# A change to a kernel

A Trainium2 kernel in raw Bass. Each change is traced through the code before it is run; then its result is given, and at the end why.

## The inputs

The reference program's inputs, by name, type and shape:

~~~text
r_x: float32 [1024, 2048]
ids: int32 [1024, 4]
tbl_0: float32 [10000, 4]
tbl_1: float32 [10000, 4]
tbl_2: float32 [1000000, 4]
tbl_3: float32 [1000, 4]
W_top1: float32 [2560, 512]
b_top1: float32 [512]
W_top2: float32 [512, 256]
b_top2: float32 [256]
W_top3: float32 [256, 1]
L0_rec_er_W1: float32 [2048, 2048]
L0_rec_er_b1: float32 [2048]
L0_rec_er_g1: float32 [2048]
L0_rec_er_be1: float32 [2048]
L0_rec_er_W2: float32 [2048, 2048]
L0_rec_er_b2: float32 [2048]
L0_rec_ei_W1: float32 [2048, 2048]
L0_rec_ei_b1: float32 [2048]
L0_rec_ei_g1: float32 [2048]
L0_rec_ei_be1: float32 [2048]
L0_rec_ei_W2: float32 [2048, 2048]
L0_rec_ei_b2: float32 [2048]
L0_rec_Wq_r: float32 [512, 512]
L0_rec_bq_r: float32 [512]
L0_rec_Wq_i: float32 [512, 512]
L0_rec_bq_i: float32 [512]
L0_rec_Wk_r: float32 [512, 512]
L0_rec_bk_r: float32 [512]
L0_rec_Wk_i: float32 [512, 512]
L0_rec_bk_i: float32 [512]
L0_rec_Wv_r: float32 [512, 512]
L0_rec_bv_r: float32 [512]
L0_rec_Wv_i: float32 [512, 512]
L0_rec_bv_i: float32 [512]
L0_rec_Wo_r: float32 [512, 512]
L0_rec_bo_r: float32 [512]
L0_rec_Wo_i: float32 [512, 512]
L0_rec_bo_i: float32 [512]
L0_rec_int_Wr: float32 [4, 512, 512]
L0_rec_int_Wi: float32 [4, 512, 512]
L0_rec_meas_Mr: float32 [512, 512]
L0_rec_meas_Mi: float32 [512, 512]
L0_rec_post_W: float32 [512, 512]
L0_rec_post_b: float32 [512]
L0_rec_post_g: float32 [512]
L0_rec_post_be: float32 [512]
~~~

## The kernel

This version passes the check below. Parts that the changes do not touch are left out, as marked.

~~~python
from contextlib import ExitStack
import numpy as np
import concourse.bass as bass
from concourse import mybir
F32 = mybir.dt.float32
F32R = mybir.dt.float32r
BF16 = mybir.dt.bfloat16
I32 = mybir.dt.int32
ALU = mybir.AluOpType
ACT = mybir.ActivationFunctionType
AX = mybir.AxisListType
P = 128
B = 1024
HID = 2048
D = 512
N = 4
HEADS = 8
HD = D // HEADS
KT = HID // P
KQ = 4
PIECES = KT // KQ
HALF = 512
LN_EPS = 1e-5
ENC_TILES = HID // P
TOP_TILES = D // P
L1_TILES = 2 * ENC_TILES + TOP_TILES
# ... lines 27 to 32 stand in the diff
(LATER_QKV, LATER_INT, LATER_MR, LATER_MI, LATER_POST, LATER_TOP1, LATER_TOP2, LATER_WO,
# ... lines 34 to 57 stand in the diff
        self.s_loaded = [sem(f"s_{c}_loaded") for c in "ri"]
# ... lines 59 to 87 stand in the diff
            return ctx.enter_context(nc.sbuf_tensor(name, shape, dt))
        self.strength = sb("strength", [P, ROW_TILES, N, N])
# ... lines 90 to 101 stand in the diff
            sems.append(ctx.enter_context(nc.semaphore(name)))
            return sems[-1]
        PLACES = 4
# ... lines 105 to 111 stand in the diff
            load_sb = buf("load_sb", [P, PLACES, B])
            with ExitStack() as statistics:
                shift, dev, dev_sum, dev_sq, mean_bc, rstd_bc = (
                    statistics.enter_context(nc.sbuf_tensor(name, [P, B], F32))
                    for name in ("shift", "dev", "dev_sum", "dev_sq", "mean_bc", "rstd_bc"))
            later = buf("later", [P, SPLIT_PLACES, 2, SPLIT_WIDTH], F32R)
            bias = buf("bias_cols", [P, ALL_TILES])
            ln_g = buf("ln_g", [P, 2 * ENC_TILES])
            ln_b = buf("ln_b", [P, 2 * ENC_TILES])
# ... lines 121 to 132 stand in the diff
        w_rounded = sem("w_rounded")
        w_split = sem("w_split")
        piece_used = sem("piece_used")
        loaded = [sem(f"loaded{j}") for j in range(PLACES)]
# ... lines 137 to 143 stand in the diff
        ln_step = sem("ln_step")
        part_means = sem("part_means")
# ... lines 146 to 165 left out
        def _(sp):
# ... lines 167 to 174 left out
            def load(source, j, before):
                if not (isinstance(before, int) and before == 0):
                    sp.wait_ge(load_used[j], before)
                sp.dma_start(load_sb[:, j, :], source).then_inc(loaded[j], 16)
# ... lines 179 to 247 left out
            def split(tile, first=False):
                for q in range(PIECES):
                    pool.wait_ge(w_loaded[q], 16 * (tile + 1))
                    if not first:
                        pool.wait_ge(piece_used, PIECES * (tile - 1) + q + 1)
                    pool.tensor_tensor(w[0][:, q, :], w_stage[:, q, :], zeros[:], ALU.add) \
                        .then_inc(w_rounded, 1)
                    pool.wait_ge(w_rounded, PIECES * tile + q + 1)
                    pool.tensor_tensor(w[1][:, q, :], w_stage[:, q, :], w[0][:, q, :].bitcast(F32),
                                       ALU.subtract).then_inc(w_split, 1)
# ... lines 258 to 408 left out
        def _(dve):
# ... lines 410 to 489 left out
            with dve.Fori(0, SPLITS // SPLIT_PLACES) as i:
                for c in range(SPLIT_PLACES):
                    dve.wait_ge(later_rounded, SPLIT_PLACES * i + c + 1)
                    dve.tensor_tensor(later[:, c, 1, :], load_sb[:, c, :], later[:, c, 0, :].bitcast(F32),
# ... lines 494 to 509 stand in the diff
        def sem(name):
# ... lines 511 to 533 stand in the diff
        bank_full = sem("bank_full")
# ... lines 535 to 545 left out
        same_row_set = sem("same_row_set")
# ... lines 547 to 553 stand in the diff
        FILLS = 4 * DK + 2 * SETS
# ... lines 555 to 561 stand in the diff
                sp.sem_inc(o_stored[j], 16)
            def store_o(tile):
                for h in range(HEADS):
                    sp.wait_ge(o_out, 2 + HEADS * tile + h + 1)
                    sp.dma_start(scr["o"][tile, h], o_sb[:, h % OUTS, :, :].rearrange("p n b -> p (n b)")) \
                        .then_inc(o_stored[h % OUTS], 16)
            with sp.Fori(0, ROW_TILES - 1) as tile:
                for c in range(2):
# ... lines 570 to 578 stand in the diff
            pool.memset(ident[:], 0.0).then_inc(consts_set, 1)
            pool.memset(spread_t[:], 0.0).then_inc(consts_set, 1)
# ... lines 581 to 587 stand in the diff
                        out=strength[:, tile, n, :], out_offset=None, in_=t[f"tbl_{n}"],
# ... lines 589 to 593 left out
        def _(pe):
            def fill_bank(tile, x, products):
                pe.wait_ge(bank_read, FILLS * tile + x + 1)
# ... lines 597 to 599 left out
                last.then_inc(bank_full, 1)
# ... lines 601 to 662 left out
            pe.sem_inc(bank_full, FILLS)
# ... lines 664 to 669 left out
        @block.scalar
# ... lines 671 to 677 stand in the diff
            def read_qk(tile, et, m):
                act.wait_ge(bank_full, FILLS * (tile + 1) + 4 * et + m + 1)
                if m == 0:
                    act.wait_ge(scores_done, HEADS * tile + 2 * et + 2)
                imag, par = m // 2, et % 2
                here = slice(imag * HD, (imag + 1) * HD)
# ... lines 684 to 703 left out
            def read_o(tile, h):
                act.wait_ge(o_done, 4 + HEADS * tile + h + 1)
                act.wait_ge(o_stored[h % OUTS], 16 * (HEADS // OUTS * tile + h // OUTS + 1))
                act.activation(o_sb[:, h % OUTS, :, :].rearrange("p n (g b) -> p g n b", b=GR),
                               ps_o[h % 2].rearrange("p (g n b) -> p g n b", n=N, b=GR), ACT.Identity,
                               bias=v_bias[:, h:h + 1]).then_inc(o_out, 1)
# ... lines 710 to 735 left out
        def _(dve):
# ... lines 737 to 792 left out
            def turn(tile, pair):
                dve.wait_ge(o_done, HEADS * tile + 2 * pair + 2)
# ... lines 795 to 800 left out
            def attend(tile, more):
                for h in range(HEADS):
                    keep_own_row(tile, h)
                magnitudes(tile)
# ... lines 805 to 810 stand in the diff
                    for pair in range(2 * half, 2 * half + 2):
# ... lines 812 to 814 left out
            split_s(0, 1)
# ... lines 816 to 823 stand in the diff
                      for part in ("hi", "lo")]
        self.stage = ctx.enter_context(nc.sbuf_tensor("int_stage", [P, 2, KH, 2, EH], F32))
        self.matrix_stage = self.stage[:].rearrange("p j k m e -> p (j k m e)")
        self.rounded = ctx.enter_context(nc.semaphore("int_rounded"))
        self.loaded = [ctx.enter_context(nc.semaphore(f"int_loaded{kh}")) for kh in range(2)]
        self.split = [ctx.enter_context(nc.semaphore(f"int_split{kh}")) for kh in range(2)]
        self.state_loaded = [ctx.enter_context(nc.semaphore(f"int_state_loaded{n}")) for n in range(N)]
        self.state_ready = ctx.enter_context(nc.semaphore("int_state_ready"))
    def load(self, eng, source, n, kh):
        if n:
            eng.wait_ge(self.split[kh], n)
        eng.dma_start(self.stage[:, kh, :, :, :].rearrange("p k m e -> p (k m e)"),
                      source[n, :, kh * KH * D:(kh + 1) * KH * D]).then_inc(self.loaded[kh], 16)
    def load_split(self, eng, later, n):
        for m in range(2):
            for x in range(2):
                eng.dma_start(self.parts[x][:, n, :, 1 + m, :].bitcast(F32),
                              later[LATER_INT + 2 * n + m, :, x * SPLIT_WIDTH:(x + 1) * SPLIT_WIDTH]
                              .rearrange("p (k e) -> p k e", k=DK)).then_inc(self.state_loaded[n], 16)
    def negate(self, act, n):
        act.wait_ge(self.state_loaded[n], 64)
        for x in range(2):
            last = act.activation(self.parts[x][:, n, :, 0, :], self.parts[x][:, n, :, 2, :].bitcast(F32),
                                  ACT.Copy, scale=-1.0)
        last.then_inc(self.state_ready, 1)
    def round(self, act, n):
        for kh in range(2):
            hi = self.parts[0][:, n, KH * kh:KH * (kh + 1), :, :]
            act.wait_ge(self.loaded[kh], 16 * (n + 1))
            act.activation(hi[:, :, 1:3, :], self.stage[:, kh, :, :, :], ACT.Copy)
            act.activation(hi[:, :, 0, :], self.stage[:, kh, :, 1, :], ACT.Copy, scale=-1.0) \
                .then_inc(self.rounded, 1)
    def low(self, eng, n, kh):
        hi, lo = (x[:, n, KH * kh:KH * (kh + 1), :, :] for x in self.parts)
        eng.wait_ge(self.rounded, 2 * n + kh + 1)
        eng.tensor_tensor(lo[:, :, 1:3, :], self.stage[:, kh, :, :, :], hi[:, :, 1:3, :].bitcast(F32),
                          ALU.subtract)
        eng.tensor_tensor(lo[:, :, 0, :], hi[:, :, 2, :].bitcast(F32), self.stage[:, kh, :, 1, :],
                          ALU.subtract).then_inc(self.split[kh], 1)
def load_later_matrix(eng, later, at, parts, done):
    for h in range(2):
        for x in range(2):
            eng.dma_start(parts[x][:, KH * h:KH * (h + 1), :].rearrange("p k e -> p (k e)").bitcast(F32),
                          later[at + h, :, x * SPLIT_WIDTH:(x + 1) * SPLIT_WIDTH]).then_inc(done, 16)
# ... lines 868 to 874 stand in the diff
        places = [x[:, at:at + self.PLACES * DK * D].rearrange("p (w k e) -> p w k e", w=self.PLACES, k=DK)
# ... lines 876 to 923 stand in the diff
            for kh in range(2):
                int_w.load(pool, t["int_w"], 0, kh)
            for n in range(N):
                for kh in range(2):
                    int_w.low(pool, n, kh)
                    if n + 1 < N:
# ... lines 930 to 945 stand in the diff
                    dve.wait_ge(attn_rounded, FILLS * tile + DK * c + et + 1)
# ... lines 947 to 955 stand in the diff
                    split_o(tile + 1, c)
# ... lines 957 to 959 left out
        def _(pe):
            pe.sem_inc(bank_read, FILLS)
            with pe.Fori(0, ROW_TILES) as tile:
                for c in range(2):
                    pe.wait_ge(wo_loaded[c], 64)
                    pe.wait_ge(o_split, 2 * tile + c + 1)
                    for et in range(DK):
                        pe.wait_ge(bank_read, FILLS * tile + DK * c + et + 1)
                        n = 0
# ... lines 969 to 975 stand in the diff
        @block.scalar
# ... lines 977 to 983 stand in the diff
                    for et in range(KH * kh, KH * (kh + 1)):
                        x = DK * c + et
                        act.wait_ge(bank_full, FILLS * (tile + 1) + x + 1)
                        act.activation(attn_sb[:, kh, 0, et % KH, :], banks[:, x, :], ACT.Identity,
                                       bias=wo_bias[:, c, et:et + 1]).then_inc(attn_rounded, 1)
                    act.wait_ge(attn_rounded, FILLS * tile + DK * c + KH * (kh + 1))
                    act.wait_ge(bank_read, FILLS * (tile + 1) + DK * c + KH * (kh + 1))
                    act.dma_start(scr["attn"][tile, c, kh],
                                  attn_sb[:, kh, :, :, :].rearrange("p a k x -> p (a k x)").bitcast(F32)) \
                        .then_inc(attn_stored[kh], 16)
            for n in range(N):
                for c in range(2):
                    project(n, c)
                int_w.round(act, n)
# ... lines 998 to 1050 stand in the diff
                  for i in range(2)]
        sup_t = [meas.sup_t,
                 [a[:].rearrange("p s a k x -> p (s a k x)")[:, i * 2 * DK * HALF:(i + 1) * 2 * DK * HALF]
                  .rearrange("p (c k x) -> p c k x", c=2, k=DK) for i in range(2)]]
        amp_t = [meas.amp, [x[:, 0, :, :] for x in sup_t[0]]]
        z_t = [[x[:, 1, :, :] for x in sup_t[0]], [x[:, 0, :, :] for x in sup_t[1]]]
        h1_t = [[x[:, 1, :, :] for x in sup_t[1]], meas.amp]
        h2 = y[:, 0:2, :]
        y_out = y_sum[0:1, :]
        TOP2_WIDTH = D // 2
        MR, MI, NEG_MI = meas.MR, meas.MI, meas.NEG_MI
# ... lines 1062 to 1068 stand in the diff
        ri_out = sem("ri_out")
        mag2_done = sem("mag2_done")
# ... lines 1071 to 1086 left out
        tiny_set = sem("tiny_set")
# ... lines 1088 to 1123 left out
        NORM_GROUPS = (slice(0, 4), slice(4, 6), slice(6, 7), slice(7, 8))
# ... lines 1125 to 1156 left out
        def rows(h):
            return slice(h * HALF, (h + 1) * HALF)
        block = ctx.enter_context(nc.Block())
        ROOT_SCALE = float(2 ** 15)
        COS_SCALE = 4.0 / ROOT_SCALE ** 2
        TINY = 1e-26
# ... lines 1163 to 1186 stand in the diff
                load_a(tile, tile)
                store(tile - BEHIND, tile - BEHIND, 0)
            for tile in range(BEHIND):
                load_a(tile + ROW_TILES, tile)
# ... lines 1191 to 1195 left out
            def stored(u):
                sp.wait_ge(sup_stored, 16 * (u + 2))
            def load_tile(tile):
                sp.dma_start(places[tile % 2], scr["sup"][tile].rearrange("c p e -> p c e")) \
# ... lines 1200 to 1249 left out
            sp.wait_ge(y_stored, 16)
        @block.gpsimd
# ... lines 1252 to 1263 stand in the diff
                pool.wait_ge(part_done, N * TURN + n + 1)
                int_w.load_split(pool, scr["later"], n)
        @block.tensor
        def _(pe):
            def chunk_of_state(u, j, x, n):
                c, kh = x // 2, x % 2
                cols = slice(1, 3) if c == 0 else slice(0, 2)
# ... lines 1271 to 1313 left out
            def turn(tile):
# ... lines 1315 to 1321 left out
                    pe.wait_ge(sup_split, at - 1)
                out_bank = turn_bank(tile)
# ... lines 1324 to 1330 stand in the diff
            turn(2)
            turn(3)
# ... lines 1333 to 1356 left out
            def measure(n, m):
                real, imag = ([x[:, c, :, :] for x in sup_t[n // DK]] for c in range(2))
                terms = [(m_real, real), (m_neg, imag)] if m else [(m_imag, real), (m_real, imag)]
# ... lines 1360 to 1422 left out
        def _(act):
            act.sem_inc(ri_out, 4)
# ... lines 1425 to 1430 stand in the diff
                act.activation(s_raw[:, j, :, :].rearrange("p i j -> p (i j)"), flat, ACT.Copy)
                act.activation(s_scaled[:, j, :, :].rearrange("p i j -> p (i j)"), flat, ACT.Copy,
                               scale=1.0 / COS_SCALE).then_inc(s_ready, 1)
            def read(u, j, pairs=range(2)):
                for pair in pairs:
                    states = slice(2 * pair, 2 * pair + 2)
                    act.wait_ge(part_done, N * u + 2 * (pair + 1))
# ... lines 1438 to 1444 left out
            def roots(u):
                act.wait_ge(mag2_done, u + 1)
                act.activation(root, mag2_flat, ACT.Abs_reciprocal_sqrt, scale=ROOT_SCALE ** 2,
                               bias=tiny[:]).then_inc(root_done, 1)
# ... lines 1449 to 1494 left out
            def square_tile(tile):
# ... lines 1496 to 1498 left out
                act.activation(unread[:], places[tile % 2].rearrange("p c e -> p (c e)"), ACT.Square,
                               accum_out=norm[:, tile:tile + 1]).then_inc(tile_squared, 1)
# ... lines 1501 to 1507 stand in the diff
                if tile < 2:
                    act.wait_ge(tile_loaded[tile % 2], 16 * 3)
                act.activation(places[tile % 2], places[tile % 2], ACT.Copy,
                               scale=norm[:, tile:tile + 1]).then_inc(scaled, 1)
# ... lines 1512 to 1520 left out
            def amp_root(n):
                part = m_sq[:, n % 2, 0, :]
# ... lines 1523 to 1539 left out
                act.dma_start(places[tile % 2], scr["sup"][tile].rearrange("c p e -> p c e")) \
# ... lines 1541 to 1646 left out
        def _(dve):
# ... lines 1648 to 1712 left out
            def iteration(u, j):
                products(u)
                magnitudes(u + 1)
                cosines(u)
# ... lines 1717 to 1722 stand in the diff
                for j in range(2):
# ... lines 1724 to 1730 left out
            def invert(group):
                dve.wait_ge(norm_done, group + 1)
                cols_of_group = norm[:, NORM_GROUPS[group]]
                dve.reciprocal(cols_of_group, cols_of_group).then_inc(inverted, 1)
            def low_tile(tile):
                dve.wait_ge(sup_rounded, at_turn(tile) + 1)
                hi, lo = turned_parts(tile)
# ... lines 1738 to 1856 left out
def build(nc, t, out):
    scr = {"u": nc.dram_tensor("u_scratch", [ALL_TILES, P, B], F32, kind="Internal").ap(),
           "h": nc.dram_tensor("h_scratch", [2 * ENC_TILES, P, B], F32, kind="Internal").ap()}
    scr["o"] = nc.dram_tensor("o_scratch", [ROW_TILES, HEADS, P, NB], F32, kind="Internal").ap()
    scr["attn"] = nc.dram_tensor("attn_scratch", [ROW_TILES, 2, 2, P, 2 * KH * NB], F32, kind="Internal").ap()
    scr["later"] = nc.dram_tensor("later_scratch", [SPLITS, P, 2 * SPLIT_WIDTH], F32, kind="Internal").ap()
# ... lines 1863 to 1878 stand in the diff
        return np.concatenate([v.reshape(-1, P).T for v in vectors], axis=1)
    def lhs_tiles(*mats):
        m = np.concatenate(mats, axis=1)
        return m.reshape(m.shape[0] // P, P, -1, P).transpose(2, 1, 0, 3).reshape(-1, P, m.shape[0])
# ... lines 1883 to 1886 left out
    int_w = np.stack([f[e + w].reshape(N, 2, EH, DK, P) for w in ("int_Wr", "int_Wi")]) \
        .transpose(2, 1, 5, 4, 0, 3)
    later = np.concatenate(
# ... lines 1890 to 1926 left out
~~~

## The check

Each version is built for the chip and then run in the instruction-level simulator with its race detector on. The run must end, and the outputs must be finite and agree with the reference within bounds. A version can fail by a data race, a semaphore race, a deadlock, NaN or inf, wrong values, a read of memory that it has not written, or a refusal by the build. The simulator fills memory that was never written with NaN and refuses most reads of bytes that still belong to an earlier tile.

## Change 1, to the kernel above

~~~diff
--- before.py
+++ after.py
@@ -27,6 +27,7 @@
 ALL_TILES = L1_TILES + 2 * ENC_TILES
 JOBS = 4
 PARTS = ((0, 0), (0, 1), (1, 0))
+PAIRS = ((0, 1), (0, 2), (0, 3), (1, 2), (1, 3), (2, 3))
 SPLIT_PLACES = 3
 SPLIT_PER_PAIR = 2 * SPLIT_PLACES
 SPLIT_WIDTH = 1024
@@ -34,24 +35,17 @@
  SPLITS) = 0, 12, 20, 22, 24, 26, 28, 29, 33
 SETS = 4
 GROUPS = 16
+GR = P // GROUPS
+TOKENS = 4 * GR
+SUBS = GROUPS // SETS
+NB = N * P
 ROW_TILES = B // P
 DK = D // P
-class AttentionInputs:
-    PLACE = (0, 4, 1, 5, 2, 3)
-    FREED_BY = (0, 0, 1, 1, 2, 3)
+KH = DK // 2
+EH = D // 2
+class Links:
+    O_PLACES = 4
     def __init__(self, ctx, nc):
-        def sb(name, shape, dt=F32):
-            return ctx.enter_context(nc.sbuf_tensor(name, shape, dt))
-        self.mats = sb("qkv", [P, 6, 2, DK, D], F32R)
-        self.q_cat = sb("q_cat", [P, 2, 2, GROUPS, P // GROUPS * N])
-        self.spread_t = sb("spread_t", [P, 2, 2, SETS, GROUPS // SETS, P // GROUPS * N])
-        si = [sb(f"si_{part}", [P, DK, SETS, P], F32R) for part in ("hi", "lo")]
-        self.k_both = sb("k_both", [P, 2, 2, 2, GROUPS, P // GROUPS * N])
-        self.v_sb = sb("v_sb", [P, SETS, HEADS, 2, HD])
-        self.s_stage = [sb(f"s{c}_stage", [P, DK, N, P]) for c in "ri"]
-        sr = [sb(f"sr_{part}", [P, DK, SETS, P], F32R) for part in ("hi", "lo")]
-        self.s = [sr, si]
-    def set_semaphores(self, ctx, nc):
         def sem(name):
             return ctx.enter_context(nc.semaphore(name))
         self.mat_loaded = [sem(f"mat_loaded{m}") for m in range(6)]
@@ -59,29 +53,90 @@
         self.s_rounded = sem("s_rounded")
         self.s_split = sem("s_split")
         self.u_stored = [sem(f"u_stored{j}") for j in range(2)]
+        self.o_stored = [sem(f"o_stored{j}") for j in range(self.O_PLACES)]
+        self.wo_loaded = [sem(f"wo_loaded{c}") for c in range(2)]
+        self.o_loaded = [sem(f"o_loaded{c}") for c in range(2)]
+        self.o_rounded = sem("o_rounded")
+        self.o_split = sem("o_split")
+        self.attn_stored = [sem(f"attn_stored{j}") for j in range(2)]
+        self.a_loaded = [sem(f"a_loaded{x}") for x in range(4)]
+class AttentionBuffers:
+    PLACE = (4, 5, 2, 3, 0, 1)
+    FREED_BY = (0, 1, 2, 3, 0, 1)
+    def __init__(self, ctx, nc, links):
+        def sb(name, shape, dt=F32):
+            return ctx.enter_context(nc.sbuf_tensor(name, shape, dt))
+        self.links = links
+        self.v_sb = sb("v_sb", [P, SETS, HEADS, 2, HD])
+        self.k_both = sb("k_both", [P, 2, 2, 2, GROUPS, TOKENS])
+        self.s_stage = [sb(f"s{c}_stage", [P, DK, N, P]) for c in "ri"]
+        sr = [sb(f"sr_{part}", [P, DK, SETS, P], F32R) for part in ("hi", "lo")]
+        self.q_cat = sb("q_cat", [P, 2, 2, GROUPS, TOKENS])
+        self.masked = sb("masked", [P, SETS, 2 * N, GR])
+        self.scores = sb("scores", [P, HEADS, SETS, 2, N])
+        self.mag = sb("mag", [P, HEADS * SETS, N])
+        self.top = sb("top", [P, HEADS * SETS])
+        self.total = sb("total", [P, HEADS * SETS])
+        self.same_row = sb("same_row", [P, GR])
+        self.mag_eps = sb("mag_eps", [P, 1])
+        sb("attention_gap", [P, 64])
+        self.mats = sb("qkv", [P, 6, 2, DK, D], F32R)
+        si = [sb(f"si_{part}", [P, DK, SETS, P], F32R) for part in ("hi", "lo")]
+        self.spread_t = sb("spread_t", [P, 2, 2, SETS, SUBS, TOKENS])
+        self.o_sb = sb("o_sb", [P, links.O_PLACES, N, P])
+        self.spread = sb("spread", [P, HEADS // 2, SETS, N, GR])
+        self.ident = sb("ident", [P, P])
+        self.s = [sr, si]
     def part(self, x, m):
         return self.mats[:, self.PLACE[m], x]
     def load_mat(self, eng, scr, m):
         load_later_matrix(eng, scr["later"], LATER_QKV + 2 * m, [self.part(x, m) for x in range(2)],
-                          self.mat_loaded[m])
+                          self.links.mat_loaded[m])
     def load_s(self, eng, scr, tile, c, ks=range(DK)):
         source = scr["u"][L1_TILES + ENC_TILES * c:L1_TILES + ENC_TILES * (c + 1)] \
             .rearrange("(n k) p (t b) -> t p k n b", k=DK, b=P)
         for k in ks:
-            eng.dma_start(self.s_stage[c][:, k, :, :], source[tile, :, k, :, :]).then_inc(self.s_loaded[c], 16)
+            eng.dma_start(self.s_stage[c][:, k, :, :], source[tile, :, k, :, :]) \
+                .then_inc(self.links.s_loaded[c], 16)
     def split_s(self, dve, tile, c):
-        GR = P // GROUPS
         for k in range(DK):
             stage_k = self.s_stage[c][:, k, :, :].rearrange("p n (g b) -> p g n b", b=GR)
             hi_k = self.s[c][0][:, k, :, :].rearrange("p s (u n b) -> p (s u) n b", n=N, b=GR)
-            dve.tensor_copy(hi_k, stage_k).then_inc(self.s_rounded, 1)
+            dve.tensor_copy(hi_k, stage_k).then_inc(self.links.s_rounded, 1)
         for k in range(DK):
             stage_k = self.s_stage[c][:, k, :, :].rearrange("p n (g b) -> p g n b", b=GR)
             hi_k = self.s[c][0][:, k, :, :].rearrange("p s (u n b) -> p (s u) n b", n=N, b=GR)
             lo_k = self.s[c][1][:, k, :, :].rearrange("p s (u n b) -> p (s u) n b", n=N, b=GR)
-            dve.wait_ge(self.s_rounded, DK * (2 * tile + c) + k + 1)
+            dve.wait_ge(self.links.s_rounded, DK * (2 * tile + c) + k + 1)
             last = dve.tensor_tensor(lo_k, stage_k, hi_k.bitcast(F32), ALU.subtract)
-        last.then_inc(self.s_split, 1)
+        last.then_inc(self.links.s_split, 1)
+class ProjectionBuffers:
+    def __init__(self, ctx, nc, links):
+        def sb(name, shape, dt=F32):
+            return ctx.enter_context(nc.sbuf_tensor(name, shape, dt))
+        self.links = links
+        sb("projection_gap", [P, (76864 + 2 * 16384 - 106496) // 4])
+        self.o_stage = sb("o_stage", [P, 2, DK, NB])
+        o_r = sb("o_r", [P, 2, DK, NB], F32R)
+        self.wo = sb("wo", [P, 2, 2, DK, D], F32R)
+        o_i = sb("o_i", [P, 2, DK, NB], F32R)
+        self.o = [o_r, o_i]
+        self.attn_sb = sb("attn_sb", [P, 2, 2, KH, NB], F32R)
+    def load_o(self, eng, scr, tile, c):
+        for a in range(2):
+            eng.dma_start(self.o_stage[a * HD:(a + 1) * HD, c, :, :],
+                          scr["o"][tile, a::2, c * HD:(c + 1) * HD, :].rearrange("k d x -> d k x")) \
+                .then_inc(self.links.o_loaded[c], 16)
+    def load_wo(self, eng, scr, c):
+        load_later_matrix(eng, scr["later"], LATER_WO + 2 * c, [self.wo[:, c, x] for x in range(2)],
+                          self.links.wo_loaded[c])
+    def split_o(self, dve, tile, c):
+        hi, lo = (self.o[c][:, x] for x in range(2))
+        dve.wait_ge(self.links.o_loaded[c], 32 * (tile + 1))
+        dve.tensor_copy(hi, self.o_stage[:, c, :, :]).then_inc(self.links.o_rounded, 1)
+        dve.wait_ge(self.links.o_rounded, 2 * tile + c + 1)
+        dve.tensor_tensor(lo, self.o_stage[:, c, :, :], hi.bitcast(F32), ALU.subtract) \
+            .then_inc(self.links.o_split, 1)
 class AttentionConstants:
     def __init__(self, ctx, nc):
         def sb(name, shape, dt=F32):
@@ -90,12 +145,14 @@
         self.qk_bias = sb("qk_bias", [P, 5, DK])
         self.v_bias = sb("v_bias", [P, HEADS])
         self.ids = sb("ids", [P, ROW_TILES, N], I32)
+        self.wo_bias = sb("wo_bias", [P, 2, DK])
         self.loaded = ctx.enter_context(nc.semaphore("a_consts_loaded"))
     def load(self, eng, t):
         eng.dma_start(self.qk_bias[:, 0:4, :], t["qk_bias"]).then_inc(self.loaded, 16)
         eng.dma_start(self.v_bias[:], t["v_bias"]).then_inc(self.loaded, 16)
         eng.dma_start(self.ids[:], t["ids"]).then_inc(self.loaded, 16)
-def encoders_phase(nc, t, scr, att_ctx, att_consts):
+        eng.dma_start(self.wo_bias[:], t["wo_bias"]).then_inc(self.loaded, 16)
+def encoders_phase(nc, t, scr, att_ctx, att_consts, links):
     with ExitStack() as ctx:
         sems = []
         def sem(name):
@@ -105,7 +162,6 @@
         with ExitStack() as buffers:
             def buf(name, shape, dt=F32):
                 return buffers.enter_context(nc.sbuf_tensor(name, shape, dt))
-            mov = [buf("mov_hi", [P, KT, B], F32R), buf("mov_lo", [P, KT, B], F32R)]
             w_stage = buf("w_stage", [P, PIECES, KQ * P])
             w = [buf("w_hi", [P, PIECES, KQ * P], F32R), buf("w_lo", [P, PIECES, KQ * P], F32R)]
             out_sb = buf("out_sb", [P, 2, B])
@@ -121,12 +177,12 @@
             averager = buf("averager", [P, P])
             eps = buf("eps", [P, 1])
             zeros = buf("zeros", [P, KQ * P])
+            mov = [buf("mov_hi", [P, KT, B], F32R), buf("mov_lo", [P, KT, B], F32R)]
         gelu_sb = load_sb[:, 2:4, :]
-        att = AttentionInputs(att_ctx, nc)
+        att = AttentionBuffers(att_ctx, nc, links)
         ps = ctx.enter_context(nc.psum_tensor("ps", [P, 2, B], F32))
         ps_mean = ctx.enter_context(nc.psum_tensor("ps_mean", [P, B], F32))
         ps_var = ctx.enter_context(nc.psum_tensor("ps_var", [P, B], F32))
-        att.set_semaphores(att_ctx, nc)
         consts_loaded = sem("consts_loaded")
         consts_set = sem("consts_set")
         w_loaded = [sem(f"w_loaded{q}") for q in range(PIECES)]
@@ -137,7 +193,7 @@
         load_used = [sem(f"load_used{j}") for j in range(PLACES)]
         hi_filled = sem("hi_filled")
         tile_out = sem("tile_out")
-        stored = att.u_stored
+        stored = links.u_stored
         centred = sem("centred")
         squared = sem("squared")
         tile_summed = sem("tile_summed")
@@ -494,16 +550,12 @@
                                       ALU.subtract).then_inc(later_split, 1)
             for c in range(SPLIT_PLACES):
                 dve.wait_ge(later_stored[c], 16 * (SPLITS // SPLIT_PLACES + 1))
-            dve.wait_ge(att.s_loaded[0], 16 * DK)
+            dve.wait_ge(links.s_loaded[0], 16 * DK)
             att.split_s(dve, 0, 0)
     return sorted(x.num for x in sems), att
-GR = P // GROUPS
-TOKENS = 4 * GR
-SUBS = GROUPS // SETS
-NB = N * P
 SCALE = float(HD) ** -0.5
 MAG_EPS = 1e-8
-def attention_phase(nc, t, scr, consts, att, used_sems):
+def attention_phase(nc, t, scr, consts, att, links, proj, used_sems):
     with ExitStack() as ctx:
         def sb(name, shape, dt=F32):
             return ctx.enter_context(nc.sbuf_tensor(name, shape, dt))
@@ -511,23 +563,15 @@
             return ctx.enter_context(nc.semaphore(name))
         strength, qk_bias, v_bias, ids = consts.strength, consts.qk_bias, consts.v_bias, consts.ids
         s, q_cat, k_both, v_sb, spread_t = att.s, att.q_cat, att.k_both, att.v_sb, att.spread_t
-        masked = sb("masked", [P, SETS, 2 * N, GR])
-        scores = sb("scores", [P, HEADS, SETS, 2, N])
-        mag = sb("mag", [P, HEADS * SETS, N])
-        top = sb("top", [P, HEADS * SETS])
-        total = sb("total", [P, HEADS * SETS])
-        spread = sb("spread", [P, HEADS // 2, SETS, N, GR])
-        OUTS = 4
-        o_sb = sb("o_sb", [P, OUTS, N, P])
-        same_row = sb("same_row", [P, GR])
-        ident = sb("ident", [P, P])
-        mag_eps = sb("mag_eps", [P, 1])
+        masked, scores, mag, top, total = att.masked, att.scores, att.mag, att.top, att.total
+        spread, o_sb, same_row, ident, mag_eps = att.spread, att.o_sb, att.same_row, att.ident, att.mag_eps
+        OUTS = links.O_PLACES
         banks = ctx.enter_context(nc.psum_tensor("banks", [P, 4, HALF], F32))
         ps_x = ctx.enter_context(nc.psum_tensor("ps_x", [P, 4, HALF], F32))
         ps_scores = ps_x[:, 0, 0:SETS * 2 * TOKENS]
         ps_o = [ps_x[:, 2, :], ps_x[:, 3, :]]
-        consts_loaded, mat_loaded = consts.loaded, att.mat_loaded
-        s_loaded, s_split = att.s_loaded, att.s_split
+        consts_loaded, mat_loaded = consts.loaded, links.mat_loaded
+        s_loaded, s_split, o_stored = links.s_loaded, links.s_split, links.o_stored
         consts_set = sem("a_consts_set")
         bias_negated = sem("bias_negated")
         gathered = sem("gathered")
@@ -547,7 +591,6 @@
         turned = sem("turned")
         o_done = sem("o_done")
         o_out = sem("o_out")
-        o_stored = [sem(f"o_stored{j}") for j in range(OUTS)]
         block = ctx.enter_context(nc.Block())
         BANKS = 4
         QK_PLACES = 2 * 2
@@ -555,7 +598,7 @@
         @block.sync
         def _(sp):
             for j in range(2):
-                sp.wait_ge(att.u_stored[j], 16 * (ALL_TILES // 2))
+                sp.wait_ge(links.u_stored[j], 16 * (ALL_TILES // 2))
             att.load_s(sp, scr, 0, 1, ks=range(DK - 1, DK))
             sp.sem_clear(range(used_sems[0], used_sems[-1] + 1))
             for j in range(OUTS):
@@ -570,9 +613,13 @@
                     sp.wait_ge(s_split, 2 * tile + c + 1)
                     att.load_s(sp, scr, tile + 1, c)
                 store_o(tile)
+            for j in range(OUTS):
+                sp.wait_ge(o_stored[j], 16 * (HEADS // OUTS + 1))
+            sp.wait_ge(bank_full, FILLS * ROW_TILES + 4 * DK)
+            for c in range(2):
+                proj.load_o(sp, scr, 0, c)
+                proj.load_wo(sp, scr, c)
             store_o(ROW_TILES - 1)
-            for j in range(OUTS):
-                sp.wait_ge(o_stored[j], 16 * (HEADS // OUTS * ROW_TILES + 1))
         @block.gpsimd
         def _(pool):
             pool.memset(mag_eps[:], MAG_EPS).then_inc(consts_set, 1)
@@ -581,7 +628,7 @@
             pool.wait_ge(consts_set, 3)
             pool.affine_select(out=ident[:], in_=ident[:], compare_op=ALU.not_equal, fill=1.0,
                                base=0, pattern=[[-1, P]], channel_multiplier=1).then_inc(consts_set, 1)
-            pool.wait_ge(consts_loaded, 48)
+            pool.wait_ge(consts_loaded, 64)
             for tile in range(ROW_TILES):
                 for n in range(N):
                     pool.indirect_dma_start(
@@ -671,7 +718,7 @@
         def _(act):
             act.sem_inc(bank_read, BANKS)
             act.sem_inc(o_out, 2)
-            act.wait_ge(consts_loaded, 48)
+            act.wait_ge(consts_loaded, 64)
             act.mul(qk_bias[:, 4, :], qk_bias[:, 3, :], -1.0).then_inc(bias_negated, 1)
             act.wait_ge(bias_negated, 1)
             act.wait_ge(consts_set, CONSTS)
@@ -805,6 +852,8 @@
                 less_maximum(tile)
                 if more:
                     split_s(tile + 1, 0)
+                else:
+                    proj.split_o(dve, 0, 0)
                 weights(tile)
                 for half in range(2):
                     spread_weights(tile, half)
@@ -816,8 +865,6 @@
             with dve.Fori(0, ROW_TILES - 1) as tile:
                 attend(tile, True)
             attend(ROW_TILES - 1, False)
-EH = D // 2
-KH = DK // 2
 class InterferenceWeights:
     def __init__(self, ctx, nc):
         self.parts = [ctx.enter_context(nc.sbuf_tensor(f"int_{part}", [P, N, DK, 3, EH], F32R))
@@ -868,7 +915,7 @@
 class MeasurementInputs:
     PLACES = 4
     MR, MI, NEG_MI, AMP = range(PLACES)
-    def __init__(self, ctx, nc, int_w):
+    def __init__(self, int_w):
         flat = [x[:].rearrange("p n k m e -> p (n k m e)") for x in int_w.parts]
         at = 2 * DK * HALF
         self.sup_t = [x[:, 0:at].rearrange("p (c k x) -> p c k x", c=2, k=DK) for x in flat]
@@ -876,48 +923,80 @@
                   for x in flat]
         self.wts = places
         self.amp = [x[:, self.AMP] for x in places]
-        self.ident = ctx.enter_context(nc.sbuf_tensor("m_ident", [P, P], F32))
-        self.eps = ctx.enter_context(nc.sbuf_tensor("m_eps", [P, 1], F32))
-def output_projection_phase(nc, t, scr, int_w):
-    with ExitStack() as ctx:
+class FinishBuffers:
+    CHUNKS = 4
+    def __init__(self, ctx, nc, links, int_w):
         def sb(name, shape, dt=F32):
             return ctx.enter_context(nc.sbuf_tensor(name, shape, dt))
+        self.links = links
+        self.sup = sb("sup", [P, 2, EH])
+        self.s_raw = sb("s_raw", [P, 2, N, N])
+        self.s_scaled = sb("s_scaled", [P, 2, N, N])
+        self.tiny = sb("tiny", [P, 1])
+        self.unity = sb("unity", [P, 1])
+        self.norm = sb("norm", [P, ROW_TILES])
+        self.w3 = sb("w3", [P, 2])
+        self.cols = sb("top_cols", [P, 3 * DK + 2])
+        self.eps_ln = sb("top_eps", [P, 1])
+        self.eps = sb("m_eps", [P, 1])
+        self.ident = sb("m_ident", [P, P])
+        sb("finish_gap", [P, 16])
+        self.a = sb("a_parts", [P, self.CHUNKS, 2, KH, NB], F32R)
+        self.a_flat = self.a[:].rearrange("p s a k x -> p (s a k x)").bitcast(F32)
+        self.ri = sb("ri", [P, 2, N, 2, EH])
+        self.unread = sb("unread", [P, 2 * D])
+        self.averager = sb("top_averager", [P, P])
+        with ExitStack() as units:
+            def unit_sb(name, shape, dt=F32):
+                return units.enter_context(nc.sbuf_tensor(name, shape, dt))
+            self.unit = unit_sb("unit", [P, N, 2, EH])
+            self.sq = unit_sb("ri_squares", [P, N, 2, EH])
+            self.mag2 = unit_sb("mag2", [P, N, EH])
+            self.prod = unit_sb("prod", [P, len(PAIRS), 2, EH])
+            self.zero = unit_sb("zero", [P, N, EH], BF16)
+            with ExitStack() as pair_terms:
+                self.terms = pair_terms.enter_context(nc.sbuf_tensor("f_terms", [P, N - 1, N, EH], F32))
+            self.zeros = unit_sb("pair_zeros", [P, len(PAIRS), EH], BF16)[:]
+            unit_sb("f_terms_rest", [P, (N - 1) * N * EH - len(PAIRS) * EH // 2])
+        self.post_w = [sb(f"post_{part}", [P, DK, D], F32R) for part in ("hi", "lo")]
+        self.y = sb("y", [P, DK, B])
+        self.y_sum = sb("y_sum", [P, B])
+        self.x_part = sb("x_part", [P, 2, HALF])
+        self.ln_std = sb("ln_std", [P, 2, HALF])
+    def load_chunk(self, eng, scr, tile, x):
+        eng.dma_start(self.a_flat[:, x * DK * D:(x + 1) * DK * D], scr["attn"][tile, x // 2, x % 2]) \
+            .then_inc(self.links.a_loaded[x], 16)
+def output_projection_phase(nc, t, scr, int_w, consts, links, proj, finish):
+    with ExitStack() as ctx:
         def sem(name):
             return ctx.enter_context(nc.semaphore(name))
         SLOTS = 2
-        wts = [sb("wo_hi", [P, 2, DK, D], F32R), sb("wo_lo", [P, 2, DK, D], F32R)]
-        o_stage = sb("o_stage", [P, 2, DK, NB])
-        o = [sb("o_hi", [P, 2, DK, NB], F32R), sb("o_lo", [P, 2, DK, NB], F32R)]
-        attn_sb = sb("attn_sb", [P, SLOTS, 2, KH, NB], F32R)
-        wo_bias = sb("wo_bias", [P, 2, DK])
+        attn_sb, wo_bias = proj.attn_sb, consts.wo_bias
         banks = ctx.enter_context(nc.psum_tensor("wo_banks", [P, 2 * DK, NB], F32))
-        bias_loaded = sem("wo_bias_loaded")
-        wo_loaded = [sem(f"wo_loaded{c}") for c in range(2)]
-        o_loaded = [sem(f"o_loaded{c}") for c in range(2)]
-        o_rounded = sem("o_rounded")
-        o_split = sem("o_split")
+        wo_loaded, o_split, attn_stored = links.wo_loaded, links.o_split, links.attn_stored
         bank_full = sem("wo_bank_full")
         attn_rounded = sem("attn_rounded")
         bank_read = sem("wo_bank_read")
-        attn_stored = [sem(f"attn_stored{j}") for j in range(SLOTS)]
         block = ctx.enter_context(nc.Block())
         FILLS = 2 * DK
+        def wait_attention_stored(eng):
+            for j in range(links.O_PLACES):
+                eng.wait_ge(links.o_stored[j], 16 * (HEADS // links.O_PLACES * ROW_TILES + 1))
         @block.sync
         def _(sp):
-            sp.dma_start(wo_bias[:], t["wo_bias"]).then_inc(bias_loaded, 16)
-            def load(tile, c, first=False):
-                if not first:
-                    sp.wait_ge(o_split, 2 * (tile - 1) + c + 1)
-                for a in range(2):
-                    sp.dma_start(o_stage[a * HD:(a + 1) * HD, c, :, :],
-                                 scr["o"][tile, a::2, c * HD:(c + 1) * HD, :].rearrange("k d x -> d k x")) \
-                        .then_inc(o_loaded[c], 16)
-            for c in range(2):
-                load(0, c, first=True)
-                load_later_matrix(sp, scr["later"], LATER_WO + 2 * c, [w[:, c, :, :] for w in wts], wo_loaded[c])
+            wait_attention_stored(sp)
             with sp.Fori(1, ROW_TILES) as tile:
                 for c in range(2):
-                    load(tile, c)
+                    sp.wait_ge(o_split, 2 * (tile - 1) + c + 1)
+                    proj.load_o(sp, scr, tile, c)
+            for kh in range(2):
+                sp.wait_ge(attn_stored[kh], 16 * 3)
+            sp.wait_ge(o_split, 2 * ROW_TILES)
+            for x in range(2):
+                finish.load_chunk(sp, scr, 0, x)
+            sp.wait_ge(bank_full, FILLS * ROW_TILES + DK)
+            for x in range(2, 4):
+                finish.load_chunk(sp, scr, 0, x)
         @block.gpsimd
         def _(pool):
             pool.wait_ge(o_split, 1)
@@ -930,16 +1009,10 @@
                         int_w.load(pool, t["int_w"], n + 1, kh)
         @block.vector
         def _(dve):
-            def split(stage, parts, rounded, done, count):
-                dve.tensor_copy(parts[0], stage).then_inc(rounded, 1)
-                dve.wait_ge(rounded, count)
-                dve.tensor_tensor(parts[1], stage, parts[0].bitcast(F32), ALU.subtract).then_inc(done, 1)
             dve.sem_inc(bank_full, FILLS)
             def split_o(tile, c):
-                dve.wait_ge(o_loaded[c], 32 * (tile + 1))
                 dve.wait_ge(bank_full, FILLS * tile + DK * (c + 1))
-                split(o_stage[:, c, :, :], [x[:, c, :, :] for x in o], o_rounded, o_split,
-                      2 * tile + c + 1)
+                proj.split_o(dve, tile, c)
             def low_attn(tile, c):
                 for et in range(DK):
                     hi, lo = (attn_sb[:, et // KH, part, et % KH, :] for part in range(2))
@@ -947,9 +1020,9 @@
                     dve.scalar_tensor_tensor(lo, banks[:, DK * c + et, :], wo_bias[:, c, et:et + 1],
                                              hi.bitcast(F32), ALU.add, ALU.subtract) \
                         .then_inc(bank_read, 1)
-            for c in range(2):
-                split_o(0, c)
-            dve.wait_ge(bias_loaded, 16)
+            split_o(0, 1)
+            wait_attention_stored(dve)
+            dve.wait_ge(consts.loaded, 64)
             with dve.Fori(0, ROW_TILES - 1) as tile:
                 for c in range(2):
                     low_attn(tile, c)
@@ -969,7 +1042,7 @@
                         for k in range(DK):
                             for wp, op in PARTS:
                                 last = pe.matmul(banks[:, DK * c + et, :],
-                                                 wts[wp][:, c, k, et * P:(et + 1) * P], o[op][:, c, k, :],
+                                                 proj.wo[:, c, wp, k, et * P:(et + 1) * P], proj.o[c][:, op, k, :],
                                                  start=n == 0, stop=n == 3 * DK - 1)
                                 n += 1
                         last.then_inc(bank_full, 1)
@@ -977,7 +1050,8 @@
         def _(act):
             for j in range(SLOTS):
                 act.sem_inc(attn_stored[j], 16)
-            act.wait_ge(bias_loaded, 16)
+            act.wait_ge(consts.loaded, 64)
+            wait_attention_stored(act)
             def project(tile, c):
                 for kh in range(2):
                     act.wait_ge(attn_stored[kh], 16 * (2 * tile + c + 1))
@@ -998,53 +1072,25 @@
             with act.Fori(N, ROW_TILES) as tile:
                 for c in range(2):
                     project(tile, c)
-            for j in range(SLOTS):
-                act.wait_ge(attn_stored[j], 16 * (2 * ROW_TILES + 1))
-PAIRS = ((0, 1), (0, 2), (0, 3), (1, 2), (1, 3), (2, 3))
-def interference_and_top_phase(nc, t, scr, strength, out, int_w, meas):
+def interference_and_top_phase(nc, t, scr, strength, out, int_w, meas, links, finish):
     with ExitStack() as ctx:
-        def sb(name, shape, dt=F32):
-            return ctx.enter_context(nc.sbuf_tensor(name, shape, dt))
         def sem(name):
             return ctx.enter_context(nc.semaphore(name))
-        CHUNKS = 4
-        a = sb("a_parts", [P, CHUNKS, 2, KH, NB], F32R)
-        ri = sb("ri", [P, 2, N, 2, EH])
-        sup = sb("sup", [P, 2, EH])
-        s_raw = sb("s_raw", [P, 2, N, N])
-        s_scaled = sb("s_scaled", [P, 2, N, N])
-        tiny = sb("tiny", [P, 1])
-        unity = sb("unity", [P, 1])
-        norm = sb("norm", [P, ROW_TILES])
-        unread = sb("unread", [P, 2 * D])
-        w3 = sb("w3", [P, 2])
-        cols = sb("top_cols", [P, 3 * DK + 2])
-        eps_ln = sb("top_eps", [P, 1])
-        averager = sb("top_averager", [P, P])
-        with ExitStack() as units:
-            def unit_sb(name, shape, dt=F32):
-                return units.enter_context(nc.sbuf_tensor(name, shape, dt))
-            unit = unit_sb("unit", [P, N, 2, EH])
-            sq = unit_sb("ri_squares", [P, N, 2, EH])
-            mag2 = unit_sb("mag2", [P, N, EH])
-            prod = unit_sb("prod", [P, len(PAIRS), 2, EH])
-            zero = unit_sb("zero", [P, N, EH], BF16)
-            with ExitStack() as pair_terms:
-                terms = pair_terms.enter_context(nc.sbuf_tensor("f_terms", [P, N - 1, N, EH], F32))
-            zeros = unit_sb("pair_zeros", [P, len(PAIRS), EH], BF16)[:]
-            unit_sb("f_terms_rest", [P, (N - 1) * N * EH - len(PAIRS) * EH // 2])
+        CHUNKS = finish.CHUNKS
+        a, a_flat, ri, sup, s_raw, s_scaled = (finish.a, finish.a_flat, finish.ri, finish.sup, finish.s_raw,
+                                               finish.s_scaled)
+        tiny, unity, norm, unread, w3, cols = (finish.tiny, finish.unity, finish.norm, finish.unread, finish.w3,
+                                               finish.cols)
+        eps_ln, averager = finish.eps_ln, finish.averager
+        unit, sq, mag2, prod, zero, terms, zeros = (finish.unit, finish.sq, finish.mag2, finish.prod, finish.zero,
+                                                    finish.terms, finish.zeros)
+        post_w, y, y_sum, x_part, ln_std = (finish.post_w, finish.y, finish.y_sum, finish.x_part, finish.ln_std)
         root = sq[:].rearrange("p n c e -> p (n c e)")[:, 0:N * EH]
         newton = sq[:].rearrange("p n c e -> p (n c e)")[:, N * EH:]
         mag2_flat = mag2[:].rearrange("p n e -> p (n e)")
         cos = prod[:, :, 0, :]
         weighted = prod[:, 0:N, :, :]
         f = terms[:, 0, :, :]
-        post_w = [sb(f"post_{part}", [P, DK, D], F32R) for part in ("hi", "lo")]
-        y = sb("y", [P, DK, B])
-        y_sum = sb("y_sum", [P, B])
-        x_part = sb("x_part", [P, 2, HALF])
-        ln_std = sb("ln_std", [P, 2, HALF])
-        a_flat = a[:].rearrange("p s a k x -> p (s a k x)").bitcast(F32)
         m_sq = ri[:, 0, :, :, :].rearrange("p n c e -> p (n c e)").rearrange("p (n c x) -> p n c x", n=2, c=2)
         ln_sq = ri[:, 1, :, :, :].rearrange("p n c e -> p (n c e)").rearrange("p (n c x) -> p n c x", n=2, c=2)
         places = [int_w.matrix_stage[:, i * 2 * D:(i + 1) * 2 * D].rearrange("p (c e) -> p c e", c=2)
@@ -1062,7 +1108,7 @@
         top1_w = [x[:, MR] for x in meas.wts]
         top2_w = [x[:, MI, :, 0:TOP2_WIDTH] for x in meas.wts]
         banks = ctx.enter_context(nc.psum_tensor("ri_banks", [P, 2, N, 2, EH], F32))
-        a_loaded = [sem(f"a_loaded{x}") for x in range(CHUNKS)]
+        a_loaded = links.a_loaded
         chunk_used = sem("chunk_used")
         part_done = sem("part_done")
         s_ready = sem("s_ready")
@@ -1163,24 +1209,25 @@
         UNITS = 2 * ROW_TILES
         LAST = UNITS - 1
         TURN = ROW_TILES - 1
+        def wait_projection_stored(eng):
+            for j in range(2):
+                eng.wait_ge(links.attn_stored[j], 16 * (2 * ROW_TILES + 1))
         @block.sync
         def _(sp):
-            def load_a(u, tile, first=False):
+            def load_a(u, tile):
                 for x in range(CHUNKS):
-                    if not first:
-                        if x < CHUNKS - 1:
-                            sp.wait_ge(chunk_used, (CHUNKS - 1) * (u - 1) + x + 1)
-                        else:
-                            sp.wait_ge(part_done, N * u)
-                    sp.dma_start(a_flat[:, x * DK * D:(x + 1) * DK * D], scr["attn"][tile, x // 2, x % 2]) \
-                        .then_inc(a_loaded[x], 16)
+                    if x < CHUNKS - 1:
+                        sp.wait_ge(chunk_used, (CHUNKS - 1) * (u - 1) + x + 1)
+                    else:
+                        sp.wait_ge(part_done, N * u)
+                    finish.load_chunk(sp, scr, tile, x)
             def store(u, tile, half):
                 sp.wait_ge(sup_done, u + 2)
                 sp.dma_start(scr["sup"][tile, :, :, half * EH:(half + 1) * EH].rearrange("c p e -> p c e"),
                              sup[:]).then_inc(sup_stored, 16)
             BEHIND = 3
             sp.sem_inc(sup_stored, 16)
-            load_a(0, 0, first=True)
+            wait_projection_stored(sp)
             for tile in range(1, BEHIND):
                 load_a(tile, tile)
             with sp.Fori(BEHIND, ROW_TILES) as tile:
@@ -1252,12 +1299,12 @@
         def _(pool):
             pool.memset(tiny[:], TINY).then_inc(tiny_set, 1)
             pool.memset(unity[:], COS_SCALE).then_inc(tiny_set, 1)
-            pool.memset(meas.eps[:], MAG_EPS).then_inc(tiny_set, 1)
-            pool.memset(meas.ident[:], 0.0).then_inc(tiny_set, 1)
+            pool.memset(finish.eps[:], MAG_EPS).then_inc(tiny_set, 1)
+            pool.memset(finish.ident[:], 0.0).then_inc(tiny_set, 1)
             pool.memset(averager[:], 1.0 / P).then_inc(tiny_set, 1)
             pool.memset(eps_ln[:], LN_EPS).then_inc(tiny_set, 1)
             pool.wait_ge(tiny_set, 6)
-            pool.affine_select(out=meas.ident[:], in_=meas.ident[:], compare_op=ALU.not_equal,
+            pool.affine_select(out=finish.ident[:], in_=finish.ident[:], compare_op=ALU.not_equal,
                                fill=1.0, base=0, pattern=[[-1, P]], channel_multiplier=1) \
                 .then_inc(tiny_set, 1)
             for n in range(N):
@@ -1324,7 +1371,7 @@
                 for c in range(2):
                     for k in range(DK):
                         last = pe.transpose(out_bank[:, c, k, :],
-                                            places[tile % 2][:, c, k * P:(k + 1) * P], meas.ident[:])
+                                            places[tile % 2][:, c, k * P:(k + 1) * P], finish.ident[:])
                 last.then_inc(turned, 1)
             pe.wait_ge(tiny_set, 7)
             by_state(LAST, 1, states=range(2))
@@ -1425,6 +1472,7 @@
             act.sem_inc(zero_done, 1)
             act.sem_inc(terms_done, 2)
             act.wait_ge(tiny_set, 3)
+            wait_projection_stored(act)
             def strengths(u, tile, j):
                 act.wait_ge(terms_done, u + 1)
                 flat = strength[:, bass.ds(tile, 1), :, :].rearrange("p t i j -> p (t i j)")
@@ -1501,7 +1549,7 @@
             def norms(group):
                 cols_of_group = norm[:, NORM_GROUPS[group]]
                 act.wait_ge(tile_squared, NORM_GROUPS[group].stop)
-                act.activation(cols_of_group, cols_of_group, ACT.Sqrt, bias=meas.eps[:]) \
+                act.activation(cols_of_group, cols_of_group, ACT.Sqrt, bias=finish.eps[:]) \
                     .then_inc(norm_done, 1)
             def scale(tile, group):
                 act.wait_ge(inverted, group + 1)
@@ -1717,6 +1765,7 @@
                 unit_vectors(u + 1, 1 - j)
                 sum_terms(u)
                 weigh_states(u, j)
+            wait_projection_stored(dve)
             magnitudes(0)
             unit_vectors(0, 0)
             with dve.Fori(0, TURN // 2) as i:
@@ -1863,16 +1912,18 @@
     scr["sup"] = nc.dram_tensor("sup_scratch", [ROW_TILES, 2, P, D], F32, kind="Internal").ap()
     with ExitStack() as whole:
         consts = AttentionConstants(whole, nc)
-        strength = consts.strength
+        links = Links(whole, nc)
         with ExitStack() as att_ctx:
-            used_sems, att = encoders_phase(nc, t, scr, att_ctx, consts)
+            used_sems, att = encoders_phase(nc, t, scr, att_ctx, consts, links)
             assert used_sems == list(range(used_sems[0], used_sems[-1] + 1))
-            attention_phase(nc, t, scr, consts, att, used_sems)
-        with ExitStack() as ctx:
-            int_w = InterferenceWeights(ctx, nc)
-            output_projection_phase(nc, t, scr, int_w)
-            meas = MeasurementInputs(ctx, nc, int_w)
-            interference_and_top_phase(nc, t, scr, strength, out, int_w, meas)
+        int_w = InterferenceWeights(whole, nc)
+        with ExitStack() as proj_ctx:
+            proj = ProjectionBuffers(proj_ctx, nc, links)
+            attention_phase(nc, t, scr, consts, att, links, proj, used_sems)
+        finish = FinishBuffers(whole, nc, links, int_w)
+        output_projection_phase(nc, t, scr, int_w, consts, links, proj, finish)
+        meas = MeasurementInputs(int_w)
+        interference_and_top_phase(nc, t, scr, consts.strength, out, int_w, meas, links, finish)
 def _layouts(i):
     f = {k: np.asarray(v) for k, v in i.items()}
     def cols(*vectors):
~~~

### Trace

1. Hunks in order.
 - Constants `PAIRS`, `GR`, `TOKENS`, `SUBS`, `NB`, `KH`, `EH` move to the top.
 - `Links` holds the semaphores that live across phases.
 - `AttentionBuffers` reorders the attention SBUF and sets new `PLACE` and `FREED_BY`.
 - `ProjectionBuffers` holds `o_stage`, `o_r`, `wo`, `o_i`, `attn_sb` behind a gap.
 - `wo_bias` joins the constants (waits 48 to 64).
 - Encoder: `mov` is allocated last.
 - Attention: SP loads tile 0 of `o` and all of `wo` early, DVE runs `split_o(dve, 0, 0)`, and the final `o_stored` waits leave.
 - `FinishBuffers` takes the interference buffers.
 - Projection: the `o_stored` waits arrive, four `a` chunks are prefetched, and the final `attn_stored` waits leave.
 - Interference: `wait_projection_stored` on SP, ACT and DVE.
 - `build`: `int_w` goes into `whole` before attention.

2. Encoder layout, bytes past the constants (padding each buffer to 32). `w_stage` 0–8192, `w` to 24576, `out_sb` to 32768, `load_sb` to 49152, `later` to 73728, `bias` 288 to 74016, `ln_g`, `ln_b` to 74272, `averager` to 74784, `eps` to 74816, `zeros` to 76864. That matches the 76864 in `projection_gap`. `mov_hi` ends at 142400, `mov_lo` at 207936.

3. Attention layout. `v_sb` 0–16384, `k_both` to 32768, `s_stage` to 49152, `sr` to 65536, `q_cat` to 73728, small buffers plus the 256-byte gap to 76864, `mats` to 175168, `si` to 191552, `spread_t` to 199744, `o_sb` to 207936, `spread` to 209984, `ident` to 210496. The constants add 512+96+32+128+32 = 800, so 211296. The limit is 224 KiB less 16 KiB, about 208 KiB (the Trainium skill's SBUF page). It fits by about 1,500.

4. Do matrices loaded during the encoder land on live `mov` data? One place is 16384 bytes, one four-row piece of `mov`. Places 0–3 are hi pieces 0–3; places 4 and 5 are lo pieces 0 and 1. `PLACE = (4, 5, 2, 3, 0, 1)` with `FREED_BY = (0, 1, 2, 3, 0, 1)` names exactly the right piece for each. `s_stage` still covers `load_sb` and `sr` still covers the first two places of `later`, whose stores DVE awaits before `att.split_s(dve, 0, 0)`.

5. `k_both` now covers `out_sb`, whose last stores may cross into attention. ACT writes `k_both` from Q/K fills. SP issues the last imaginary `load_s` slice only after its `u_stored` waits, and `split_s(0, 1)` needs that slice. The PE's fill lines are left out; the chain u_stored, s_loaded, s_split, bank_full is the expected one.

6. Projection layout. `int_w.parts` 0–98304, `int_stage` to 106496, gap 3136 to 109632. Then `o_stage` is place 2 (109632–126016), `o_r` place 3, `wo` places 4 and 5 (to 175168), `o_i` is `si`, `attn_sb` is `spread_t` plus `o_sb` (to 207936).

7. Early loads in attention: are the weights below them still read? m 0–3 (Q, K) sit in places 4, 5, 2, 3; V sits in 0 and 1, where nothing is loaded. SP does `sp.wait_ge(bank_full, FILLS * ROW_TILES + 4 * DK)`: 24·8+16 = 208. With the initial 24, tile 7's sixteenth fill gives 24+168+16 = 208, the last Q/K fill. The matmuls complete in program order (the Trainium skill's tensor-engine page), so the weights are dead. The DRAM read of tile 0 follows `o_stored[j] >= 48`, the initial 16 plus tile 0's two stores; ACT keeps one store in flight per slot.

8. Can this hang? DVE in the last `attend` waits `o_loaded[0] >= 32` after `less_maximum(7)`, which needs tile 7's scores and hence its Q/K fills. SP's wait therefore needs nothing DVE does later. ACT's `read_o(7, 0..3)` needs tile 6's stores, issued before; `store_o(7)` follows. No cycle.

9. Stores of tile 7 are now in flight as the block ends. They read `o_sb`, which is `attn_sb` slot 1. ACT and DVE both call `wait_attention_stored` (16·17) before their first `attn_sb` write; SP does before reading DRAM tiles 1–7. DVE's `split_o(0, 1)` precedes its wait but writes only `o_i`. Pool and `int_w.round` stay below 106496. Closed.

10. `wo` indexing: `proj.wo[:, c, wp, k, ...]` matches parts `wo[:, c, x]`, and `o[c][:, op, k, :]` matches `split_o`. `o_split` counts 1 from attention and 15 more, 16 at the end.

11. `dve.sem_inc(bank_full, FILLS)` used to precede the first `o_split`, hence every PE increment. Now `o_split >= 1` already holds, so PE may increment for tile 0, c=0 beside it. Does a wait become ambiguous? PE can reach only 4 without DVE, since c=1 needs `o_split >= 2`, which DVE posts after its `sem_inc`. DVE waits 8, and ACT waits 9 to 12 for those fills. Each needs DVE's 8 plus the named PE increments, in either order. No wait can be met by a wrong set, though a strict checker of unordered increments might object.

12. Finish layout. Small buffers run 106496–109632 after the 64-byte gap. `a` is 109632–142400: chunks 0, 1 on `o_stage`, 2, 3 on `o_r`. Then `ri` to 158784, `unread` to 162880, averager to 163392, units to 210496; the overlay `post_w` to `ln_std` ends at 208448. With constants, 211296 again.

13. Prefetch. `attn_stored[kh] >= 48` is 16 plus tile 0's two stores, each single in flight. Chunks 0, 1 follow `o_split >= 16`, so `o_stage` is read out. Chunks 2, 3 follow `bank_full >= 68`: 8+56+4, tile 7's last c=0 fill, the last read of `o_r`. Both closed.

14. Stores of `attn_sb` in flight into the last block cover `prod`, `zero` and part of `terms`. SP, ACT and DVE wait 272. Pool does not wait, but its printed body writes only `tiny`, `unity`, `eps`, `ident`, `averager`, `eps_ln`: the gap and 162880–163392, old `wo`, dead after the block. DVE code at 1648–1712 is left out.

15. Semaphores: `Links` is allocated before the encoder's, so the contiguity assert holds, and the cleared range excludes it. The `int_w` semaphores move earlier; the allocator's reuse is not shown.

16. Weighing: the matrices on `mov`, the early `o_stage` and `wo` loads and the `a` chunks each land on a piece boundary with a matching count. The riskiest new access is the early `o_stage`/`wo` load over Q/K weights, closed by the 208 wait. The remaining doubt is the unordered `bank_full` increments, a possible semaphore race, and hidden lines. The forecast is that the version passes.

Verdict before the run: it passes the check (chance of passing: 69 in 100).

### Result

The version passed the check.

## Why change 1 passed

A near version failed with a data race:

~~~text
RaceCondition: Single-core race (core 0)
READ(mov_hi) without proper synchronization with prior op WRITE(qkv) that updates mat_loaded0 to 16, but this READ only waited on mat_loaded0 >= 0. The prior op is SDMA packets on HWDGE queue of SP (qSPDynamicHW) engines 0,1,2,3,4,5,6,7,8,9,10,11,12,13,14,15 (#399 on engine 0).
Prior Instruction I-876 :  SP DMACopy wait:S[piece_used]>=269 out=[dt.float32@qkv_set+16384:[[24576, 128], [1, 1024]]] in=[dt.float32@later_scratch_set:[[2048, 128], [1, 1024]]] queue=qSPDynamicHW mode=Copy oob_is_err=True cce_op=AluOpType.bypass single_packet=False ant_dge_precooked=True  update:S[mat_loaded0]+=16
[cut]
~~~

From that version to this one:

~~~diff
--- before.py
+++ after.py
@@ -80,5 +80,5 @@
         self.same_row = sb("same_row", [P, GR])
         self.mag_eps = sb("mag_eps", [P, 1])
-        sb("attention_gap", [P, 56])
+        sb("attention_gap", [P, 64])
         self.mats = sb("qkv", [P, 6, 2, DK, D], F32R)
         si = [sb(f"si_{part}", [P, DK, SETS, P], F32R) for part in ("hi", "lo")]
~~~

The place that could most easily have broken is the overlay of the QKV matrices on `mov`, filled by SP while the last encoder tile is still being multiplied. Where a 16384-byte place lies on `mov`, it must stay inside pieces whose release SP has waited for before that load.

The small buffers before `mats` hold 1024+1024+512+128+128+32+32 = 2880 bytes. With `sb("attention_gap", [P, 64])` they hold 3136, so `mats` starts at 73728+3136 = 76864, where `mov_hi` starts. Place 4 then starts at 142400, the first byte of `mov_lo`.

In the near version the gap is 56 columns, 32 bytes less. Place 4 starts at 142368, so its first 32 bytes lie on the end of `mov_hi`, in piece 3. The message shows this DMA: `qkv_set+16384` is element 16384 = 4·4096, place 4, which is `PLACE[0]`, and it updates `mat_loaded0`. Its wait, `piece_used` >= 269 = 4·67+1, covers only piece 0 of the last tile, so piece 3 may still be read. The message names READ(mov_hi) but cuts the reader; a PE matmul is likely.

The rule comes from the code and the message: a piece-wise release protects a load only if the load stays inside the pieces whose release its wait covers.

On a chip. No chip run of this version is shown, and a pass in the simulator leaves that open.

The trace in hindsight. The forecast was right. Step 4 decided it, on the sums of steps 2 and 3; the near run shows 32 bytes less is enough to break it. Step 14 is false in "its printed body writes only" the named constants: Pool also calls `int_w.load_split`, which starts DMAs into `int_w.parts`, bytes 0 to 98304. That is clear of `attn_sb` at 191552 to 207936, so the conclusion stands. Step 14 also lists `prod` as covered whole; `prod` is 183872 to 196160, so `attn_sb` covers only its last 4608 bytes, which does not change the conclusion either. Step 5 guessed the PE's chain, and step 14 left DVE lines open. The pass settles, for the simulator, step 11's doubt about unordered `bank_full` increments and step 15's about semaphore reuse.

To carry over. When buffers of a later phase are laid over pieces that are freed one at a time, add up the bytes in front of both, padding included, and check that each place begins and ends inside pieces whose release its wait covers.
